# A change to a kernel

A Trainium2 kernel in raw Bass. Each change is traced through the code before it is run; then its result is given, and at the end why.

## The inputs

From the reference program:

~~~python
kernel_name = 'mk_prb_d1_jaxref_r4_0c5936'
_drawn_inputs = setup_inputs
def setup_inputs(seed: int=0):
    np.random.seed(seed)
    _w = jnp.asarray
    def _L0_attn_setup():
        import jax, jax.numpy as jnp
        import numpy as np
        HIDDEN = 512
        KEY = 512
        EPS = 1e-05
        key = jax.random.key(seed)
        k1, k2, k3 = jax.random.split(key, 3)
        B, S = (4, 512)
        x = jax.random.normal(k1, (B, S, HIDDEN), dtype=jnp.float32)
        bq = 1.0 / np.sqrt(HIDDEN)
        qkv = jax.random.uniform(k2, (HIDDEN, KEY * 3), minval=-bq, maxval=bq, dtype=jnp.float32)
        bo = 1.0 / np.sqrt(KEY)
        o_proj = jax.random.uniform(k3, (KEY, HIDDEN), minval=-bo, maxval=bo, dtype=jnp.float32)
        gamma = jnp.ones((HIDDEN,), dtype=jnp.float32)
        beta = jnp.zeros((HIDDEN,), dtype=jnp.float32)
        return {'x': x, 'qkv': qkv, 'o_proj': o_proj, 'gamma': gamma, 'beta': beta}
    _L0_attn_in = _L0_attn_setup()
    def _L0_ffn_setup():
        import jax, jax.numpy as jnp
        import numpy as np
        def _sparsify_2to4(h):
            B, S, I = h.shape
            g = h.reshape(B, S, I // 4, 4)
            a = jnp.abs(g)
            _, idx = jax.lax.top_k(a, 2)
            pos = jnp.arange(4)
            mask = (pos == idx[..., 0:1]) | (pos == idx[..., 1:2])
            return (g * mask.astype(g.dtype)).reshape(B, S, I)
        key = jax.random.key(seed)
        k1, k2, k3, k4 = jax.random.split(key, 4)
        B, S, H, I = (4, 512, 512, 2048)
        x = jax.random.normal(k1, (B, S, H), dtype=jnp.float32)
        w_gate = jax.random.normal(k2, (H, I), dtype=jnp.float32) / np.sqrt(H)
        w_up = jax.random.normal(k3, (H, I), dtype=jnp.float32) / np.sqrt(H)
        w_down = jax.random.normal(k4, (I, H), dtype=jnp.float32) / np.sqrt(I)
        return {'x': x, 'w_gate': w_gate, 'w_up': w_up, 'w_down': w_down}
    _L0_ffn_in = _L0_ffn_setup()
    _d = {'L0_attn_x': _L0_attn_in['x'], 'L0_attn_qkv': _L0_attn_in['qkv'], 'L0_attn_o_proj': _L0_attn_in['o_proj'], 'L0_attn_gamma': _L0_attn_in['gamma'], 'L0_attn_beta': _L0_attn_in['beta'], 'L0_ffn_w_gate': _L0_ffn_in['w_gate'], 'L0_ffn_w_up': _L0_ffn_in['w_up'], 'L0_ffn_w_down': _L0_ffn_in['w_down']}
    _x0 = _d['L0_attn_x']
    _d['L0_attn_x'] = jax.random.normal(jax.random.fold_in(jax.random.key(seed), 1), (1, 2048, 512), dtype=_x0.dtype)
    del _x0
    return _d
def setup_inputs(seed=0):
    import zlib
    import numpy as np
    out = dict(_drawn_inputs(seed))
    spreads = {'L0_attn_gamma': (1.0, 0.6), 'L0_attn_beta': (0.0, 0.526)}
    factors = {'L0_attn_qkv': 3.124, 'L0_attn_o_proj': 2.993}
    for name, (base, spread) in spreads.items():
        noise = np.random.default_rng([zlib.crc32(name.encode()), seed]).standard_normal(out[name].shape)
        drawn = base * np.exp(spread * noise) if base else spread * noise
        out[name] = jnp.asarray(drawn.astype(out[name].dtype))
    for name, factor in factors.items():
        out[name] = (out[name] * factor).astype(out[name].dtype)
    return out
~~~

## The kernel

This version passes the check below. Parts that the changes do not touch are left out, as marked.

~~~python
import concourse.bass as bass
from concourse import mybir
from contextlib import ExitStack
ALU = mybir.AluOpType
ACT = mybir.ActivationFunctionType
AX = mybir.AxisListType
F32 = mybir.dt.float32
F32R = mybir.dt.float32r
BF16 = mybir.dt.bfloat16
P = 128
W = 512
EPS = 1e-5
# ... lines 13 to 17 left out
def attention_ffn(nc, x, x_t, qkv_t, o_proj, gamma, beta, w_units, w_down, out):
    _, S, D = x.shape
    KT = D // P
    NT = S // P
    NCH = S // W
    TC = W // P
    G = 4
    NJ = w_down.shape[0] // (G * P)
    SCALE = float(D) ** -0.5
    assert D == W and KT == TC == NCH == G == NJ
# ... lines 28 to 34 left out
    row_stats_dram = nc.dram_tensor("row_stats", (NCH, 4, TC, P), F32, kind="Internal").ap()
    xn_dram = nc.dram_tensor("xn_t", (NCH, KT, P, W), F32, kind="Internal").ap()
# ... lines 37 to 39 left out
    N_Q = 2 * NQ
    ND = N_Q
# ... lines 42 to 46 left out
    xh_pre, xh, z, z_round, v = ([fills(kind, c) for c in range(NCH)] for kind in ("xh_pre", "xh", "z", "z_round", "v"))
    x_stats, x_rstd, x_scale, row_turn, row_copy, xw_load, row_store, row_spread, xt_load, xn_store = (
        [(kind, c, 0) for c in range(NCH)] for kind in ("x_stats", "x_rstd", "x_scale", "row_turn", "row_copy", "xw_load", "row_store",
                                                        "row_spread", "xt_load", "xn_store"))
    stat = [fills("stat", c) for c in range(NCH)]
    xn = [fills("xn", c)[0:2] for c in range(NCH)]
    exp = [("exp", n, 0) for n in range(NT)]
    hi, lo = ([fills(kind, m) for m in range(4)] for kind in ("split_hi", "split_lo"))
    steps = [step for k in range(3) for step in (hi[0][k], hi[1][k], lo[0][k], lo[1][k], qk_round[k])]
# ... lines 56 to 60 left out
    steps += [step for k in range(KT) for step in (*xh_pre[0][k + 1:k + 2], xh[0][k], z_round[0][k])]
    steps += [*vo, *stat[1][0:2], *z[0], *stat[1][2:4], x_stats[1], x_rstd[1], xw_load[3], v[0][0],
              ("scores", 0, 0), exp[0], x_scale[1], row_copy[1], v[0][1], row_turn[1], row_store[1], row_spread[1]]
    before = {3: [z_round[1][0]]}
# ... lines 65 to 86 left out
    def wide_units(c):
        whole = [*range(TC * c)]
        return whole[2 * TC:] + whole[:2 * TC] + [*range(TC * c, TC * (c + 1))]
    def wide_parts(c):
        own = TC * c
        return [(0,), (1,), *((u, u + 1) for u in range(2, own + TC, 2))]
# ... lines 93 to 95 left out
    def softmax(c, after, behind):
        last = len(wide_parts(c)) - 1
        order = [shift[c][0], exp_wide[c][0], *after.get(-1, []), shift[c][1], split[c][0], *after.get(0, []), shift[c][2], exp_wide[c][1]]
        for j in range(1, last + 1):
# ... lines 100 to 124 left out
    def score_spans(i):
        spans = [(keys[0], len(keys)) for keys in key_tiles(i)]
# ... lines 127 to 134 left out
    def unit_cols(c, u):
        return max(0, u - TC * c) * P
    def own_at(c, u):
        return sum(W - unit_cols(c, i) for i in range(TC * c, u))
# ... lines 139 to 148 left out
        elif kind in ("qk_weight", "vo_weight", "z", "v"):
            prod_no[kind, n, k] = len(prod_no)
            split_no[kind, n, k] = len(split_no)
    PROD_RING, TURN_RING, PT_RING = 4, 3, 2
    SUM_BANK = 1
    assert all(prod_no["v", c, 0] % PROD_RING == prod_no["z", c, 0] % PROD_RING == 0 for c in WIDE)
    with ExitStack() as ctx:
        def sem(name):
            return ctx.enter_context(nc.semaphore(name))
        KB = 1024
        base = (nc.sbuf_base + 31) // 32 * 32
        def at(name, offset, shape, dt):
            return nc.alloc_sbuf_tensor_at(name, shape, dt, offset=base + offset)
        bank = [ctx.enter_context(nc.psum_tensor(f"bank{b}", [P, W], F32)) for b in range(8)]
        prod_bank, turn_bank, o_bank = bank[0:4], bank[4:7], bank[7]
        def product_bank(no):
            return bank[no] if KT <= no < 2 * KT else prod_bank[no % PROD_RING]
        def products_ahead(no):
            return 0 if no < 2 * KT else no - 2 * KT + 1 if no < 3 * KT else no - PROD_RING + 1
        keys_all = [at(name, o * KB, [P, NCH * KT * W], F32R) for name, o in (("xT_hi", 0), ("xT_lo", 32))]
        xT_hi, xT_lo = ([wide[:, c * KT * W:(c + 1) * KT * W].rearrange("p (k w) -> p k w", w=W) for c in range(NCH)] for wide in keys_all)
        xt_raw = [[at(f"xt_raw{c}_{h}", o * KB, [P, 2, W], F32) for h, o in enumerate(pair)]
                  for c, pair in enumerate(((112, 116), (16, 20), (24, 28), (120, 124)))]
        xh_raw = [at(f"xh_raw{c}", (32 + 8 * c) * KB, [P, KT, W], F32) for c in range(NCH)]
        v_hi = [at(f"v_hi{c}", (64 + 8 * c) * KB, [P, TC, D], F32R) for c in range(NCH)]
        v_lo = [at(f"v_lo{c}", (96 + 8 * c) * KB, [P, TC, D], F32R) for c in range(NCH)]
# ... lines 175 to 180 stand in the diff
        first_raw = at("first_raw", 144 * KB, [P, 2, G * W], F32)
# ... lines 182 to 188 stand in the diff
                                                              ("max_rows", (116, 22), [P, TC, P])))
        sum_pair, max_all = ({c: at(f"{name}{c}", o[c - 2] * KB, shape, F32) for c in WIDE}
                             for name, o, shape in (("sum_pair", (136, 168), [P, 2, W]), ("max_all", (140, 172), [P, W])))
        rows_late = at("rows_late", 156 * KB, [P, 2, W], F32)
        rows_wide = at("rows_wide", 88 * KB, [P, 2, TC, P], F32)
        spread = [at(f"spread{c}", o * KB, [P, 4, W], F32) for c, o in enumerate((48, 24, 56, 88))]
        warm = at("warm", 160 * KB, [P, W], BF16)
        X_hi = [at(f"X_hi{o}", 8 * o * KB, [P, 2, W], F32R) for o in range(NOP)]
        X_lo = [at(f"X_lo{o}", (8 * o + 4) * KB, [P, 2, W], F32R) for o in range(NOP)]
        b12_apart, b22_apart, t1_apart = (at(name, 8 * o * KB, [P, 2, W], F32) for name, o in (("b12_apart", B11), ("b22_apart", T2), ("t1_apart", T3)))
        X_raw = [at(f"X_raw{o}", (8 * o + 4) * KB, [P, 2, W], F32) for o in range(NOP)]
        beats_a, beats_b = at("beats_a", 160 * KB, [P, 2, W], BF16), at("beats_b", 162 * KB, [P, 2, W], BF16)
        beats_c, pair_sum = at("beats_c", 164 * KB, [P, 2, W], BF16), at("pair_sum", 166 * KB, [P, 2, W], BF16)
        wset = [at("wset0", 128 * KB, [P, 4, 2, NOP, P], F32R), at("wset1", 64 * KB, [P, 4, 2, NOP, P], F32R)]
        wsum = [at("wsum0", 128 * KB, [P, 4, 2, NOP, P], F32), at("wsum1", 64 * KB, [P, 4, 2, NOP, P], F32)]
        wsum_early = at("wsum_early", 160 * KB, [P, 4, NOP, P], F32)
# ... lines 205 to 211 left out
        hs_lo = [at(f"hs_lo{r}", o * KB, [P, W], F32R) for r, o in enumerate((156, 158, 92, 94))]
        mag_apart = at("mag_apart", 144 * KB, [P, G, W], F32)
        last_at = ((0, 8, 32), (64, 72, 80))
        last_mag = [at(f"last_mag{i}", o[0] * KB, [P, G, W], F32) for i, o in enumerate(last_at)]
        last_hi = [at(f"last_hi{i}", o[1] * KB, [P, G, W], F32R) for i, o in enumerate(last_at)]
        last_lo = [[at(f"last_lo{i}_{r}", (o[2] + 2 * r) * KB, [P, W], F32R) for r in range(G)] for i, o in enumerate(last_at)]
# ... lines 218 to 220 left out
        def small(name, cols, dt=F32):
            o = small_end[0]
            n = 1
            for c in cols:
                n *= c
            small_end[0] += (4 * n + 31) // 32 * 32
            return at(name, o, [P, *cols], dt)
        ident, causal, causal_t = small("ident", [P]), small("causal", [P]), small("causal_t", [P])
# ... lines 229 to 233 left out
        radicand = small("radicand", [NCH, 2, TC])
        rows_turned_t = small("rows_turned_t", [P])
        row_stat = small("row_stat", [NCH, 4, TC, 1])
        one_rstd, neg_mean_rstd = small("one_rstd", [NT]), small("neg_mean_rstd", [NT])
        part_max = small("part_max", [2, NCH + 1])
        row_max, neg_max = small("row_max", [2]), small("neg_max", [2])
        row_sum, inv_sum = small("row_sum", [NT]), small("inv_sum", [NT])
        turned = [(xT_hi[2], xT_lo[2]), (xT_hi[3], xT_lo[3]), (v_hi[1], v_lo[1]), (v_hi[0], v_lo[0])]
        affine_loaded = sem("affine_loaded")
        xw_loaded, xt_loaded = [sem("xw0_loaded"), sem("xw1_loaded")], [sem(f"xt_loaded{c}") for c in range(NCH)]
        row_stat_stored, spread_loaded, spread0_loaded = sem("row_stat_stored"), sem("spread_loaded"), sem("spread0_loaded")
        xn_stored = [sem(f"xn_stored{c}") for c in range(NCH)]
# ... lines 246 to 255 left out
        xn_scaled, xn_ready = sem("xn_scaled"), [sem(f"xn_ready{c}") for c in range(NCH)]
        turn_full, turn_hi, turn_free = sem("turn_full"), sem("turn_hi"), sem("turn_free")
        prod_full, prod_hi, prod_free = sem("prod_full"), sem("prod_hi"), sem("prod_free")
        vec_step = sem("vec_step")
# ... lines 260 to 266 left out
        wide_full, wide_kept, max_folded = sem("wide_full"), sem("wide_kept"), sem("max_folded")
# ... lines 268 to 282 left out
        block = ctx.enter_context(nc.Block())
# ... lines 284 to 322 left out
        def raw_unit(c, u, lo=False):
            own = TC * c
            if u < min(own, 2 * TC):
                return (wide_lo if lo else wide_raw)[:, u, :]
            if u < own:
                return (more_lo if lo else more_raw)[:, u - 2 * TC, :]
            a = own_at(c, u)
            return (own_lo if lo else own_raw)[:, a:a + W - unit_cols(c, u)]
        def raw_part(c, j, lo=False):
            units, own = wide_parts(c)[j], TC * c
            u, n = units[0], len(units)
            if u < min(own, 2 * TC):
                return (wide_lo if lo else wide_raw)[:, u:u + n, :].rearrange("p u w -> p (u w)")
            if u < own:
                return (more_lo if lo else more_raw)[:, u - 2 * TC:u - 2 * TC + n, :].rearrange("p u w -> p (u w)")
            a, b = own_at(c, u), own_at(c, u + n)
            return (own_lo if lo else own_raw)[:, a:b]
        def hi_part(c, j):
            width = sum(W - unit_cols(c, u) for u in wide_parts(c)[j])
# ... lines 342 to 352 left out
        @block.sync
        def _(sp):
# ... lines 355 to 398 left out
            for kind, n, k in steps:
# ... lines 400 to 402 left out
                elif kind == "xt_load":
                    if n == 1:
                        sp.wait_ge(prod_full, prod_no["qk_weight", 0, KT - 1] + 1)
                    elif n == 2:
                        sp.wait_ge(xn_ready[1], 2)
                    else:
                        sp.wait_ge(stats_ready, NCH)
# ... lines 410 to 434 left out
                elif kind == "rows_load" and n >= NT - 2:
                    sp.wait_ge(prod_full, prod_no["v", NCH - 1, KT - 1] + 1)
                    sp.dma_start(row_slot(n), x_tiles[n]).then_inc(rows_loaded[n % 2], 16)
                elif kind == "X_load":
                    sp.wait_ge(wide_full, N_UNITS)
# ... lines 440 to 446 left out
                elif kind == "w_load":
                    sp.wait_ge(prod_full, len(prod_no))
# ... lines 449 to 512 left out
        @block.gpsimd
        def _(pool):
            nc.gpsimd.memset(ident[:], 0.0).then_inc(pool_step, 1)
            nc.gpsimd.memset(causal[:], 0.0).then_inc(pool_step, 1)
# ... lines 517 to 521 left out
            nc.gpsimd.affine_select(out=causal[:], in_=causal[:], compare_op=ALU.is_ge, fill=MASKED, base=0,
# ... lines 523 to 525 left out
            done = 4
            for kind, n, k in steps:
                if kind == "x_rstd":
                    own = slice(n * TC, (n + 1) * TC)
                    pool.wait_ge(stats_ready, n + 1)
                    var = mean_var[:, own, 1]
                    nc.gpsimd.tensor_scalar(radicand[:, n, 0, :], var, EPS, None, ALU.add).then_inc(pool_step, 1)
                    nc.gpsimd.tensor_scalar(radicand[:, n, 1, :], var, 1.0 + EPS, EPS * EPS, ALU.mult, ALU.add).then_inc(pool_step, 1)
                    done += 2
                    pool.wait_ge(pool_step, done)
                    nc.gpsimd.tensor_tensor(row_stat[:, n, 0:4:2, :, 0], radicand[:, n, :, :], neg_half[:], ALU.pow).then_inc(rstd_ready, 1)
        @block.tensor
        def _(pe):
            def three(dst, pairs, **flags):
                for n, ((l_hi, l_lo), (r_hi, r_lo)) in enumerate(pairs):
                    pe.matmul(dst, l_hi, r_hi, start=(n == 0 and flags.get("first", True)), stop=False)
# ... lines 542 to 547 stand in the diff
            def cols(t, k, a, b):
                return t[0][:, k, a:b], t[1][:, k, a:b]
            def product(kind, n, k, lhs, a, rhs, amid=0, other=None):
                pairs, dst = [(cols(lhs, q, a, a + P), cols(rhs, q, 0, W)) for q in range(KT)], bank_of_product(prod_no[kind, n, k])[:]
                if amid:
                    three(dst, pairs[:amid], last=False)
                    other(n)
                three(dst, pairs[amid:], first=(amid == 0)).then_inc(prod_full, 1)
            def keys_of(t, count, q):
                c, b = divmod(t, TC)
                if b + count <= TC:
                    return xT_hi[c][:, q, b * P:(b + count) * P], xT_lo[c][:, q, b * P:(b + count) * P]
                assert (c, b, count) == (0, TC - 1, 2)
                a, far = (c * KT + q) * W + b * P, KT * W - b * P
                hi, lo = (wide[:, a:a + 2 * far].rearrange("p (b w) -> p b w", w=far)[:, :, 0:P] for wide in keys_all)
                return hi, lo
# ... lines 564 to 569 stand in the diff
                three(dst, [(cols((zg_hi, zg_lo), q, a, a + P), keys_of(t, count, q)) for q in range(KT)]).then_inc(prod_full, 1)
            def row_bank_free(no):
                if no < TURN_RING:
                    pe.wait_ge(prod_free, 2 * KT)
            def turn_rows(n):
                c = 0 if n == 1 else n
                no = turn_no["row_turn", n]
                if no >= TURN_RING:
                    pe.wait_ge(turn_free, no - TURN_RING + 1)
                row_bank_free(no)
                pe.wait_ge(scale_ready, n + 1)
                pe.transpose(turn_bank[no % TURN_RING][0:(n + 1 - c) * 4 * TC, 0:P], row_stat[:, c:n + 1, :, :, :].rearrange("p c v t o -> p (c v t o)"),
                             ident[:]).then_inc(turn_full, 1)
            def turn_probs(n, g):
                no = turn_no["probs", n, g]
                dst_bank = turn_bank[no % TURN_RING]
# ... lines 586 to 588 left out
                for b, t in enumerate(key_tiles(n)[g]):
                    last = pe.transpose(dst_bank[:, b * P:(b + 1) * P], raw[:, n % 2, t * P:(t + 1) * P], ident[:])
                last.then_inc(turn_full, 1)
            def turn_head(n):
                pe.wait_ge(exp_ready, n + 1)
                for g in range(len(key_tiles(n))):
                    turn_probs(n, g)
            def attend_group(n, g):
                keys, slot = key_tiles(n)[g], group_no[n, g] % PT_RING
                pe.wait_ge(turn_free, turn_no["probs", n, g] + 1)
                three(attended_bank(n)[:], [((pT_hi[:, slot, b * P:(b + 1) * P], pT_lo[:, slot, b * P:(b + 1) * P]),
                                   (v_hi[g][:, b, :], v_lo[g][:, b, :])) for b, t in enumerate(keys)],
                      first=(g == 0), last=(g == len(key_tiles(n)) - 1)).then_inc(group_attended, 1)
            def wide_scores(c, u):
                t, a, seen = wide_units(c)[u], unit_cols(c, u), units_ahead[c]
                if u < PROD_RING:
                    pe.wait_ge(prod_free, prod_no["z", c, KT - 1] + 1 if c == WIDE[0] else prod_no["v", c - 1, KT - 1] + 1)
                    if c > WIDE[0] and u == SUM_BANK:
                        pe.wait_ge(sums_read, c - WIDE[0])
# ... lines 608 to 613 stand in the diff
                    last = pe.transpose(dst[:, b * P:(b + 1) * P], src(b), ident[:])
                last.then_inc(signal, 1)
            def turn_max(c):
                pe.wait_ge(rows_ready, TC * c)
                pe.wait_ge(turn_free, len(turn_no))
                pe.wait_ge(max_folded, c - WIDE[0] + 1)
                turn_four(bank[4], lambda b: max_one[c][:, b * P:(b + 1) * P], max_turned)
            def spread_max(c):
                pe.wait_ge(max_rows_ready, c - WIDE[0] + 1)
                turn_four(bank[5], lambda b: max_rows[c][:, b, :], max_spread)
            def turn_sums(c):
                if c == WIDE[-1]:
                    pe.wait_ge(prod_free, len(prod_no))
                else:
                    pe.wait_ge(prod_free, prod_no["v", c, KT - 1] + 1)
                pe.wait_ge(sums_ready, c - WIDE[0] + 1)
                turn_four(prod_bank[SUM_BANK], lambda b: sum_pair[c][:, 0, b * P:(b + 1) * P], sums_turned)
            def meet_values(c, j):
                pe.wait_ge(wide_ready, parts_ahead[c] + j + 1)
                a = 0
                for u in wide_parts(c)[j]:
                    t, skip = wide_units(c)[u], unit_cols(c, u)
                    hi, lo = hi_part(c, j)[:, a:a + W - skip], raw_unit(c, u, True)
                    a += W - skip
                    for b in range(skip // P, TC):
                        x = b * P - skip
                        last = three(bank[4 + b][:], [((hi[:, x:x + P], lo[:, x:x + P]), (v_hi[t // TC][:, t % TC, :], v_lo[t // TC][:, t % TC, :]))],
                                     first=(u == 0), last=(u == TC * c + b))
                        if u == TC * c + b:
                            last = last.then_inc(tile_met, 1)
                if j < len(wide_parts(c)) - 1:
                    last.then_inc(met, 1)
            def part(of, n, m, q, lhs, left, rhs, right):
                no = prod_no[of, n, m]
                first = q == 0 and left == right == 0
                if first and products_ahead(no):
                    pe.wait_ge(prod_free, products_ahead(no))
                return pe.matmul(product_bank(no)[:], lhs[left][:, q, m * P:(m + 1) * P], rhs[right][:, q, :],
                                 start=first, stop=(q == KT - 1 and right == 1))
            def whole_parts(of, n, q, lhs, rhs):
                for m in range(KT):
                    part(of, n, m, q, lhs, 0, rhs, 0)
                    part(of, n, m, q, lhs, 1, rhs, 0)
                    part(of, n, m, q, lhs, 0, rhs, 1).then_inc(prod_full, 1)
            def weight_round(of, q, left, right):
# ... lines 659 to 677 left out
                for m in range(KT):
                    last = part(of, 0, m, q, lhs, 0, rhs, 1)
                    if q == KT - 1:
                        last.then_inc(prod_full, 1)
            def z_round(n, q):
                lhs, rhs = (mu_hi, mu_lo), (xT_hi[n], xT_lo[n])
                pe.wait_ge(prod_free, prod_no["qk_weight", 0, KT - 1] + 1)
# ... lines 685 to 691 left out
                for m in range(KT):
                    if n == WIDE[-1] and q == 0:
                        pe.wait_ge(wide_kept, units_ahead[n] - PROD_RING + 1 + m)
# ... lines 695 to 707 left out
            for kind, n, k in steps:
# ... lines 709 to 716 left out
                elif kind == "x_turn":
                    pe.wait_ge(prod_free, 2)
                    for i in range(2):
                        pe.wait_ge(rows_wide_ready, i + 1)
                        for t in range(TC):
                            last = pe.transpose(bank[i][:, t * P:(t + 1) * P], rows_wide[:, i, t, :], ident[:])
                        last.then_inc(rows_turned, 1)
                elif kind == "v":
                    pe.wait_ge(prod_free, prod_no["vo_weight", 0, KT - 1] + 1)
                    pe.wait_ge(xh_ready, KT * (n + 1))
                    if n == WIDE[-1]:
                        pe.wait_ge(wide_kept, N_UNITS - PROD_RING + 1 + k)
                        product(kind, n, k, (xT_hi[n], xT_lo[n]), k * P, (vo_hi, vo_lo), *((3, turn_max), (2, spread_max), (), ())[k])
                        continue
                    product(kind, n, k, (xT_hi[n], xT_lo[n]), k * P, (vo_hi, vo_lo))
                elif kind == "scores":
                    pe.wait_ge(prod_free, prod_no["z", n // TC, KT - 1] + 1)
# ... lines 734 to 737 left out
                elif kind == "attend":
                    if n >= 1:
                        pe.wait_ge(rows_ready, n)
                    else:
                        pe.wait_ge(prod_free, 2 * KT)
                    pe.wait_ge(prod_free, prod_no["v", n // TC, n % TC] + 1)
# ... lines 744 to 751 left out
                elif kind == "meet":
                    u = wide_parts(n)[k][-1]
                    if u >= TC * n:
                        pe.wait_ge(prod_free, prod_no["v", n, u - TC * n] + 1)
# ... lines 756 to 758 left out
            pe.wait_ge(prod_free, len(prod_no))
            pe.wait_ge(turn_free, len(turn_no))
            def block_product(m, n, w_op, x_op, dst, first):
                for kt in range(2):
# ... lines 763 to 766 left out
                    last = pe.matmul(dst[:], u[:, 1, :], x_hi, start=False, stop=(kt == 1), skip_group_check=True)
                last.then_inc(full[m], 1)
            def gate_up(n):
                X, Y, Z = bank[0:2], bank[2:4], bank[4:6]
# ... lines 771 to 815 left out
            def bank_free(i, t):
                no, last = TC * i + t, N_Q - 1
# ... lines 818 to 820 left out
                elif i == ND - 3:
                    if t == 2:
                        pe.wait_ge(silu_ready, 4 * last + 1)
                    else:
                        pe.wait_ge(hid_ready, 4 * last + 1)
                elif i == ND - 1:
                    if t == 0:
                        pe.wait_ge(silu_ready, 4 * last + 3)
                    elif t == 1:
                        pe.wait_ge(hid_ready, 4 * last + 3)
                    else:
                        pe.wait_ge(summed[t - 2], 2 * last + 2)
            def down_part(i, t, r):
# ... lines 834 to 838 left out
                last = pe.matmul(dst, s_lo, d_h, start=False, stop=(r == G - 1 and i != ND - 3))
                if r == G - 1:
                    last.then_inc(down_full, 1)
            def last_part(dst, r, a):
# ... lines 843 to 847 left out
                last = pe.matmul(dst, s_lo, d_h, start=False, stop=(r == G - 1))
                if r == G - 1:
                    last.then_inc(down_full, 1)
# ... lines 851 to 888 left out
        @block.scalar
        def _(act):
# ... lines 891 to 895 left out
            def probs_hi(n, g):
# ... lines 897 to 901 left out
                nc.scalar.copy(pT_hi[:, gno % PT_RING, 0:width], turn_bank[no % TURN_RING][:, 0:width]).then_inc(turn_hi, 1)
            def operands_hi(q, m):
# ... lines 904 to 906 left out
                nc.scalar.copy(wset[q % 2][:, m, 0, :, :], sums_at(q, m)).then_inc(w_hi, 1)
            def down_hi(j, some=range(2)):
                for h in some:
                    act.wait_ge(dw_loaded[h], 16 * (j + 1))
                    nc.scalar.copy(dw_at(j)[:, h, 0, :, :], dw_raw_at(j)[:, h, 1, :, :]).then_inc(dw_hi, 1)
            def X_halves(p, some):
                for o in some:
# ... lines 914 to 929 left out
                    nc.scalar.copy(X_hi[o][:], (t1_apart if p and o == T1 else X_raw[o])[:]).then_inc(X_hi_ready, 1)
            act.dma_start(w_raw(0, 0)[:, 0:P], qkv_tiles[0, 0][:, 0:P]).then_inc(left_quarter_loaded, 16)
            for kind, n, k in steps:
                if kind == "split_hi" and (n, k) in ((0, 0), (1, 1)):
                    pass
                elif kind == "split_hi" and (n, k) == (1, 0):
                    act.wait_ge(w_loaded[1][0], 16)
                    nc.scalar.copy(turned[1][0][:, 0, 0:W // 2], w_raw(1, 0)[:, 0:W // 2]).then_inc(w_hi_ready[1], 1)
                elif kind == "split_hi":
                    act.wait_ge(w_loaded[n][k], 16)
                    nc.scalar.copy(turned[n][0][:, k, :], w_raw(n, k)).then_inc(w_hi_ready[n], 1)
                elif kind == "xh":
# ... lines 942 to 948 left out
                    nc.scalar.activation(xT_hi[n][:, k, :], xh_raw[n][:, k, :], ACT.Identity, bias=beta_t[:, k:k + 1]).then_inc(xh_hi_ready, 1)
                elif kind == "x_turn":
                    act.wait_ge(rows_turned, 2)
                    for i in range(2):
                        nc.scalar.copy(spread[0][:, 2 + i, :], bank[i][:]).then_inc(rows_kept, 1)
                elif kind in ("qk_weight", "vo_weight", "z") or (kind == "v" and n < NCH - 1) or kind == "v_keep":
                    kind = "v" if kind == "v_keep" else kind
                    no = prod_no[kind, n, k]
                    dst = {"qk_weight": mu_hi, "vo_weight": vo_hi, "z": zg_hi, "v": v_hi[n]}[kind]
                    act.wait_ge(prod_full, no + 1)
                    if (kind, n, k) == ("v", 2, 0):
                        act.wait_ge(stats_ready, 3)
                    if (kind, n, k) == ("v", NCH - 1, 0):
                        act.wait_ge(xn_ready[n], 2)
                    nc.scalar.copy(dst[:, k, :], product_bank(no)[:]).then_inc(prod_hi, 1)
                elif kind == "w_hi":
                    operands_hi(n, k)
                elif kind == "rows_store" and n < OLD:
                    act.wait_ge(rows_ready, n + 1)
                    act.dma_start(resid_dram[n], rows[:, n % 2, :]).then_inc(resid_stored, 16)
                elif kind == "rows_load" and 2 <= n < OLD + 2:
                    act.wait_ge(resid_stored, 16 * (n - 1))
                    act.dma_start(rows[:, n % 2, :], x_tiles[n]).then_inc(rows_loaded[n % 2], 16)
                elif kind == "head":
                    for g in range(len(key_tiles(n))):
                        probs_hi(n, g)
                elif kind == "exp":
# ... lines 976 to 982 stand in the diff
                        act.wait_ge(prod_full, prod_no["z", NCH - 1, KT - 1] + 1)
                    nc.scalar.copy(max_all[n][:], bank[5][:]).then_inc(max_kept, 1)
                elif kind == "exp_wide":
                    act.wait_ge(shifted, parts_ahead[n] + k + 1)
                    nc.scalar.activation(raw_part(n, k), raw_part(n, k), ACT.Exp, scale=SCALE).then_inc(exp_made, 1)
                elif kind == "split":
                    act.wait_ge(exp_made, parts_ahead[n] + k + 1)
                    if k >= 3:
                        act.wait_ge(met, met_ahead[n] + k - 1)
                    nc.scalar.copy(hi_part(n, k), raw_part(n, k)).then_inc(wide_hi_ready, 1)
                elif kind == "X_hi":
                    X_halves(0, X_ORDER[n:n + 1])
            def snapshot(m, n, fill, src, dst, wait_hid, wait_hs):
                act.wait_ge(full[m], FILLS * n + fill)
                if wait_hid:
# ... lines 998 to 1000 left out
                nc.scalar.copy(dst[:], src[:]).then_inc(kept[m], 1)
            def magnitude(i, r):
                nc.scalar.activation(mag_at(i)[:, r, :], unit_of(down_half[i], r)[:], ACT.Abs).then_inc(mag_ready, 1)
            def kept_hi(i, some=range(G)):
                if i == ND - 3:
                    act.wait_ge(down_full, TC * i)
                for r in some:
                    act.wait_ge(picked, G * i + r + 1)
                    nc.scalar.copy(hs_hi_at(i)[:, r, :], unit_of(down_half[i], r)[:]).then_inc(hs_hi_ready, 1)
# ... lines 1010 to 1106 left out
        @block.vector
        def _(dve):
            made, inverse_made = [0], {}
            def step(ins):
                made[0] += 1
                ins.then_inc(vec_step, 1)
                return made[0]
# ... lines 1114 to 1119 left out
            def sums(q, some=(0, 1, 2, 3)):
# ... lines 1121 to 1124 left out
                nc.vector.tensor_tensor(s1, s3, a22, ALU.add).then_inc(w_step, 1)
# ... lines 1126 to 1139 left out
            def row_step(n):
                slot = row_slot(n)
                dve.wait_ge(rows_loaded[n % 2], 16 * (n // 2 + 1))
                rows_scaled = step(nc.vector.tensor_scalar(slot, slot, one_rstd[:, n:n + 1], neg_mean_rstd[:, n:n + 1], ALU.mult, ALU.add))
                dve.wait_ge(vec_step, inverse_made[n])
                dve.wait_ge(vec_step, rows_scaled)
# ... lines 1146 to 1149 left out
                nc.vector.scalar_tensor_tensor(out=slot, in0=attended_bank(n)[:], scalar=inv_sum[:, n:n + 1], in1=slot,
                                               op0=ALU.mult, op1=ALU.add).then_inc(rows_ready, 1)
            def X_sum(dst, a, b):
                nc.vector.tensor_tensor(dst[:], a[:], b[:], ALU.subtract).then_inc(X_summed, 1)
            def X_lo_half(p, i):
                o = X_order(p)[i]
                dve.wait_ge(X_hi_ready, NOP * p + i + 1)
                src = t1_apart if p and o == T1 else X_raw[o]
                nc.vector.tensor_tensor(X_lo[o][:], src[:], X_hi[o][:].bitcast(F32), ALU.subtract).then_inc(X_ready, 1)
# ... lines 1159 to 1172 left out
                dve.wait_ge(full[1], FILLS * (NQ - 1) + F_P4)
                X_sum(X_raw[T4], X_raw[B21], X_raw[T2])
            wide_done, sums_done = {}, {}
            def largest(c, u):
                own, seen, half = TC * c, units_ahead[c], max_pair[c]
                if u < own:
                    if u % 2 == 0 or u == 1:
                        return
                    pair = raw_part(c, u // 2 + 1)
                    dve.wait_ge(wide_kept, seen + u + 1)
                    if u == 3:
                        first_two = wide_raw[:, 0:2, :].rearrange("p u w -> p (u w)")
                        wide_done[c] = step(nc.vector.tensor_tensor(two_halves(half), first_two, pair, ALU.max))
                    else:
                        dve.wait_ge(vec_step, wide_done[c])
                        wide_done[c] = step(nc.vector.tensor_tensor(two_halves(half), two_halves(half), pair, ALU.max))
# ... lines 1189 to 1194 stand in the diff
            def shift_part(c, j):
                if j == 0:
                    dve.wait_ge(max_kept, c - WIDE[0] + 1)
                units = wide_parts(c)[j]
                if units[0] < TC * c:
                    n = len(units)
                    block = raw_part(c, j).rearrange("p (u w) -> p u w", w=W)
                    nc.vector.tensor_tensor(block, block, max_all[c][:].rearrange("p (o w) -> p o w", o=1).broadcast_to((P, n, W)),
                                            ALU.subtract).then_inc(shifted, 1)
                    return
                for u in units:
                    last = nc.vector.tensor_tensor(raw_unit(c, u), raw_unit(c, u), max_all[c][:, unit_cols(c, u):W], ALU.subtract)
                last.then_inc(shifted, 1)
            def add_part(c, j):
                sums, units = sum_pair[c], wide_parts(c)[j]
                dve.wait_ge(exp_made, parts_ahead[c] + j + 1)
                if j < 2:
                    sums_done[c] = step(nc.vector.tensor_copy(sums[:, j, :], raw_part(c, j)))
                    return
                dve.wait_ge(vec_step, sums_done[c])
                if units[0] < TC * c:
                    sums_done[c] = step(nc.vector.tensor_tensor(two_halves(sums), two_halves(sums), raw_part(c, j), ALU.add))
                    return
                for u in units:
                    half = sums[:, u % 2, unit_cols(c, u):W]
                    sums_done[c] = step(nc.vector.tensor_tensor(half, half, raw_unit(c, u), ALU.add))
# ... lines 1221 to 1228 left out
            for kind, n, k in steps:
# ... lines 1230 to 1244 left out
                elif kind == "stat":
# ... lines 1246 to 1249 left out
                    stats_made = step(nc.vector.bn_stats(stats[:, k, :], xw[n % 2][:, k, :]))
                elif kind == "x_stats":
                    dve.wait_ge(vec_step, stats_made)
                    for t in range(TC):
                        last = nc.vector.bn_aggr(mean_var[:, n * TC + t, :], stats[:, t, :])
                    last.then_inc(stats_ready, 1)
                elif kind == "x_scale":
                    dve.wait_ge(rstd_ready, n + 1)
                    own = slice(n * TC, (n + 1) * TC)
                    mean, rstd = mean_var[:, own, 0], row_stat[:, n, 0, :, 0]
                    nc.vector.scalar_tensor_tensor(out=row_stat[:, n, 1, :, 0], in0=mean, scalar=-1.0, in1=rstd, op0=ALU.mult, op1=ALU.mult)
                    nc.vector.tensor_scalar(one_rstd[:, own], rstd, 1.0, None, ALU.add)
                    nc.vector.scalar_tensor_tensor(out=neg_mean_rstd[:, own], in0=mean, scalar=-1.0, in1=rstd, op0=ALU.mult, op1=ALU.mult)
# ... lines 1263 to 1269 left out
                elif kind == "xh_pre":
# ... lines 1271 to 1278 left out
                    part, src, gain = xh_raw[n][:, k, :], xt_raw[n][k // 2][:, k % 2, :], gamma_t[:, k:k + 1]
                    scale_row, shift_row = spread[n][:, 2, :], spread[n][:, 3, :]
                    done = step(nc.vector.scalar_tensor_tensor(out=part, in0=src, scalar=gain, in1=scale_row, op0=ALU.mult, op1=ALU.mult))
                    dve.wait_ge(vec_step, done)
                    nc.vector.scalar_tensor_tensor(out=part, in0=shift_row, scalar=gain, in1=part, op0=ALU.mult,
                                                   op1=ALU.add).then_inc(xh_scaled, 1)
                elif kind == "xn":
# ... lines 1286 to 1288 left out
                    done = step(nc.vector.tensor_tensor(t[:], t[:], row_over(n, 0), ALU.mult))
                    dve.wait_ge(vec_step, done)
                    nc.vector.tensor_tensor(t[:], t[:], row_over(n, 1), ALU.add).then_inc(xn_ready[n], 1)
# ... lines 1292 to 1302 left out
                elif kind == "xh":
                    dve.wait_ge(xh_hi_ready, KT * n + k + 1)
                    nc.vector.scalar_tensor_tensor(out=xT_lo[n][:, k, :], in0=xh_raw[n][:, k, :], scalar=beta_t[:, k:k + 1],
                                                   in1=xT_hi[n][:, k, :].bitcast(F32), op0=ALU.add, op1=ALU.subtract).then_inc(xh_ready, 1)
                elif kind in ("qk_weight", "vo_weight", "z") or (kind == "v" and n < NCH - 1) or kind == "v_keep":
                    kind = "v" if kind == "v_keep" else kind
                    no = prod_no[kind, n, k]
                    dst_hi, dst_lo = {"qk_weight": (mu_hi, mu_lo), "vo_weight": (vo_hi, vo_lo), "z": (zg_hi, zg_lo),
# ... lines 1311 to 1313 left out
                        dve.wait_ge(xn_stored[0 if n == 2 else n], 32)
                    nc.vector.tensor_tensor(dst_lo[:, k, :], product_bank(no)[:], dst_hi[:, k, :].bitcast(F32),
                                            ALU.subtract).then_inc(prod_free, 1)
                elif kind == "scores":
                    spans, slot, parts = score_spans(n), n % 2, 0
                    if n >= 2:
                        dve.wait_ge(exp_ready, n - 1)
                    for g, (first, count) in enumerate(spans):
                        no = prod_no[kind, n, g]
                        src = prod_bank[no % PROD_RING]
                        dve.wait_ge(prod_full, no + 1)
                        full_w = count * P - (P if g == len(spans) - 1 else 0)
                        if full_w:
                            last = nc.vector.tensor_scalar(raw[:, slot, first * P:first * P + full_w], src[:, 0:full_w], 1.0, None, ALU.mult,
                                                           ALU.max, accum_out=part_max[:, slot, parts:parts + 1])
                            parts += 1
# ... lines 1330 to 1336 stand in the diff
                    done = step(nc.vector.reduce_max(row_max[:, slot:slot + 1], part_max[:, slot, 0:parts + 1], AX.X))
                    dve.wait_ge(vec_step, done)
                    nc.vector.tensor_scalar(neg_max[:, slot:slot + 1], row_max[:, slot:slot + 1], -SCALE, None,
                                            ALU.mult).then_inc(max_ready, 1)
                elif kind == "head":
                    for g in range(len(key_tiles(n))):
                        probs_lo(n, g)
                    inverse_made[n] = step(nc.vector.reciprocal(inv_sum[:, n:n + 1], row_sum[:, n:n + 1]))
                elif kind == "block_sum":
                    b11, b12, b22, b21 = blocks_of(0)
                    for c in (0, 1):
                        dve.wait_ge(xn_stored[c], 32)
                    nc.vector.tensor_tensor(b11[:], b12[:], b11[:], ALU.subtract).then_inc(block_summed, 1)
                    dve.wait_ge(block_summed, 1)
                    nc.vector.tensor_tensor(b12[:], b22[:], b12[:], ALU.subtract).then_inc(block_summed, 1)
                    dve.wait_ge(block_summed, 2)
# ... lines 1353 to 1357 left out
                elif kind == "max_fold":
                    dve.wait_ge(vec_step, wide_done[n])
                    nc.vector.tensor_tensor(max_one[n][:], max_pair[n][:, 0, :], max_pair[n][:, 1, :], ALU.max).then_inc(max_folded, 1)
                elif kind == "max_turn":
                    dve.wait_ge(max_turned, n - WIDE[0] + 1)
                    done = step(nc.vector.reduce_max(wide_max[:], bank[4][:].rearrange("p (b k) -> p b k", k=P), AX.X))
                    dve.wait_ge(vec_step, done)
# ... lines 1365 to 1368 left out
                elif kind == "split":
                    add_part(n, k)
                    dve.wait_ge(wide_hi_ready, parts_ahead[n] + k + 1)
                    dve.wait_ge(vec_step, sums_done[n])
                    nc.vector.tensor_tensor(raw_part(n, k, True), raw_part(n, k), hi_part(n, k).bitcast(F32), ALU.subtract).then_inc(wide_ready, 1)
                    if k == len(wide_parts(n)) - 1:
                        nc.vector.tensor_tensor(sum_pair[n][:, 0, :], sum_pair[n][:, 0, :], sum_pair[n][:, 1, :], ALU.add).then_inc(sums_ready, 1)
                elif kind == "sum_turn":
                    dve.wait_ge(sums_turned, n - WIDE[0] + 1)
                    own = slice(n * TC, (n + 1) * TC)
                    nc.vector.reduce_sum(row_sum[:, own], prod_bank[SUM_BANK][:].rearrange("p (b k) -> p b k", k=P), AX.X).then_inc(sums_read, 1)
                    dve.wait_ge(sums_read, n - WIDE[0] + 1)
                    done = step(nc.vector.reciprocal(inv_sum[:, own], row_sum[:, own]))
                    for t in range(n * TC, (n + 1) * TC):
                        inverse_made[t] = done
# ... lines 1384 to 1387 left out
            def add_sum(m, n, src, fill, dst, snaps):
                dve.wait_ge(full[m], FILLS * n + fill)
                dve.wait_ge(kept[m], 3 * n + snaps)
                nc.vector.tensor_tensor(dst[:], src[:], dst[:], ALU.add).then_inc(summed[m], 1)
# ... lines 1392 to 1402 left out
            def add_down(i, t):
# ... lines 1404 to 1408 left out
                nc.vector.tensor_tensor(acc[:, tile, :], down_bank(i, t)[:], acc[:, tile, :], ALU.add).then_inc(added, 1)
# ... lines 1410 to 1418 left out
            def count_beats(i):
                picks = i * PICK
                dve.wait_ge(pick_step, picks + 4)
                nc.vector.tensor_tensor(pair_sum[:], beats_b[:], beats_c[:], ALU.add).then_inc(pick_step, 1)
                dve.wait_ge(pick_step, picks + 5)
                nc.vector.tensor_tensor(beats_b[:, 0, :], beats_b[:, 0, :], beats_c[:, 1, :], ALU.add).then_inc(pick_step, 1)
                nc.vector.tensor_tensor(beats_b[:, 1, :], beats_b[:, 1, :], beats_c[:, 0, :], ALU.add).then_inc(pick_step, 1)
                dve.wait_ge(pick_step, picks + 7)
                nc.vector.tensor_tensor(pair_sum[:, 0, :], pair_sum[:, 0, :], beats_a[:, 0, :], ALU.add).then_inc(pick_step, 1)
                nc.vector.tensor_tensor(pair_sum[:, 1, :], pair_sum[:, 1, :], beats_a[:, 0, :], ALU.subtract).then_inc(pick_step, 1)
                nc.vector.tensor_tensor(beats_b[:, 0, :], beats_a[:, 1, :], beats_b[:, 0, :], ALU.subtract).then_inc(pick_step, 1)
                nc.vector.tensor_tensor(beats_b[:, 1, :], beats_b[:, 1, :], beats_a[:, 1, :], ALU.add).then_inc(pick_step, 1)
# ... lines 1431 to 1579 left out
            for k, a in enumerate((0, W // 2)):
                dve.wait_ge(down_full, TC * ND + k)
                nc.vector.tensor_tensor(acc[:, tile, a:a + W // 2], last_halves[k], acc[:, tile, a:a + W // 2], ALU.add).then_inc(added, 1)
# ... lines 1583 to 1614 left out
~~~

## The check

Each version is built for the chip and then run in the instruction-level simulator with its race detector on. The run must end, and the outputs must be finite and agree with the reference within bounds. A version can fail by a data race, a semaphore race, a deadlock, NaN or inf, wrong values, a read of memory that it has not written, or a refusal by the build. The simulator fills memory that was never written with NaN and refuses most reads of bytes that still belong to an earlier tile.

## Change 1, to the kernel above

~~~diff
--- before.py
+++ after.py
@@ -175,6 +175,8 @@
         mu_hi, mu_lo = at("mu_hi", 128 * KB, [P, KT, W], F32R), at("mu_lo", 136 * KB, [P, KT, W], F32R)
         vo_hi, vo_lo = at("vo_hi", 144 * KB, [P, KT, W], F32R), at("vo_lo", 152 * KB, [P, KT, W], F32R)
         zg_hi, zg_lo = at("zg_hi", 160 * KB, [P, KT, W], F32R), at("zg_lo", 168 * KB, [P, KT, W], F32R)
+        keys_both = at("keys_both", 0, [P, 2, NCH * KT * W], F32R)
+        zg_both = at("zg_both", 160 * KB, [P, 2, KT * W], F32R)
         raw = at("raw", 176 * KB, [P, 2, G * W], F32)
         rows = at("rows", 192 * KB, [P, 2, W], F32)
         pT_hi, pT_lo = at("pT_hi", 196 * KB, [P, PT_RING, W], F32R), at("pT_lo", 200 * KB, [P, PT_RING, W], F32R)
@@ -182,7 +184,8 @@
         xw = [at(f"xw{i}", o * KB, [P, TC, D], F32) for i, o in enumerate((80, 120))]
         wide_raw, wide_lo = at("wide_raw", 176 * KB, [P, 2 * TC, W], F32), at("wide_lo", 176 * KB, [P, 2 * TC, W], F32R)
         more_raw, more_lo = at("more_raw", 48 * KB, [P, TC, W], F32), at("more_lo", 48 * KB, [P, TC, W], F32R)
-        own_raw, own_lo = at("own_raw", 196 * KB, [P, 5 * W // 2], F32), at("own_lo", 196 * KB, [P, 5 * W // 2], F32R)
+        OWN_W = 5 * W // 2
+        own_raw, own_lo = at("own_raw", 196 * KB, [P, OWN_W + P], F32), at("own_lo", 196 * KB, [P, 5 * W // 2], F32R)
         wide_hi = {c: at(f"wide_hi{c}", o * KB, [P, 2, 2 * W], F32R) for c, o in ((2, 128), (3, 160))}
         max_pair, max_one, max_rows = ({c: at(f"{name}{c}", o[c - 2] * KB, shape, F32) for c in WIDE}
                                        for name, o, shape in (("max_pair", (112, 16), [P, 2, W]), ("max_one", (118, 20), [P, W]),
@@ -542,6 +545,16 @@
                     pe.matmul(dst, l_hi, r_lo, start=False, stop=False)
                     last = pe.matmul(dst, l_lo, r_hi, start=False, stop=(n == len(pairs) - 1 and flags.get("last", True)))
                 return last
+            def narrow(bank_of, pairs):
+                both, own = bank_of[:, 0:2 * P].rearrange("p (h w) -> p h w", w=P), bank_of[:, 0:P]
+                for n, (l_hi, l_lo, r_both) in enumerate(pairs):
+                    if n < len(pairs) - 1:
+                        pe.matmul(both, l_hi, r_both, start=(n == 0), stop=False)
+                        pe.matmul(own, l_lo, r_both[:, 0, :], start=False, stop=False)
+                    else:
+                        pe.matmul(own, l_lo, r_both[:, 0, :], start=False, stop=False)
+                        last = pe.matmul(both, l_hi, r_both, start=False, stop=True)
+                return last
             def bank_of_product(no):
                 pe.wait_ge(prod_free, products_ahead(no))
                 return product_bank(no)
@@ -564,6 +577,9 @@
             def score_product(n, g):
                 t, count = score_spans(n)[g]
                 no, a = prod_no["scores", n, g], n % TC * P
+                if n == 0:
+                    narrow(bank_of_product(no), [(*cols((zg_hi, zg_lo), q, 0, P), keys_both[:, :, q * W:q * W + P]) for q in range(KT)]).then_inc(prod_full, 1)
+                    return
                 dst = bank_of_product(no)[:, 0:count * P]
                 if t // TC != (t + count - 1) // TC:
                     dst = dst.rearrange("p (b w) -> p b w", w=P)
@@ -608,6 +624,9 @@
                 else:
                     pe.wait_ge(wide_kept, seen + u - PROD_RING + 1)
                 keys = [(hi[:, :], lo[:, :]) for hi, lo in (keys_of(t, 1, q) for q in range(KT))]
+                if W - a == P:
+                    narrow(prod_bank[u % PROD_RING], [(*keys[q], zg_both[:, :, q * W + a:(q + 1) * W]) for q in range(KT)]).then_inc(wide_full, 1)
+                    return
                 three(prod_bank[u % PROD_RING][:, 0:W - a], [(keys[q], (zg_hi[:, q, a:W], zg_lo[:, q, a:W])) for q in range(KT)]).then_inc(wide_full, 1)
             def turn_four(dst, src, signal):
                 for b in range(TC):
@@ -976,7 +995,10 @@
                     exponentials(n)
                 elif kind == "wide":
                     act.wait_ge(wide_full, units_ahead[n] + k + 1)
-                    nc.scalar.copy(raw_unit(n, k), prod_bank[k % PROD_RING][:, 0:W - unit_cols(n, k)]).then_inc(wide_kept, 1)
+                    if W - unit_cols(n, k) == P:
+                        nc.scalar.copy(own_raw[:, OWN_W - P:OWN_W + P], prod_bank[k % PROD_RING][:, 0:2 * P]).then_inc(wide_kept, 1)
+                    else:
+                        nc.scalar.copy(raw_unit(n, k), prod_bank[k % PROD_RING][:, 0:W - unit_cols(n, k)]).then_inc(wide_kept, 1)
                 elif kind == "max_keep":
                     act.wait_ge(max_spread, n - WIDE[0] + 1)
                     if n == WIDE[0]:
@@ -1189,6 +1211,9 @@
                     return
                 block, a = raw_unit(c, u), unit_cols(c, u)
                 dve.wait_ge(wide_kept, seen + u + 1)
+                if W - a == P:
+                    whole = step(nc.vector.tensor_tensor(block, block, own_raw[:, OWN_W:OWN_W + P], ALU.add))
+                    dve.wait_ge(vec_step, whole)
                 masked = step(nc.vector.tensor_tensor(block[:, 0:P], block[:, 0:P], causal_t[:], ALU.add))
                 dve.wait_ge(vec_step, masked)
                 wide_done[c] = step(nc.vector.tensor_tensor(half[:, u % 2, a:W], half[:, u % 2, a:W], block, ALU.max))
@@ -1330,7 +1355,12 @@
                             if g < len(spans) - 1:
                                 last.then_inc(prod_free, 1)
                     diagonal = raw[:, slot, n * P:(n + 1) * P]
-                    nc.vector.tensor_tensor(diagonal, src[:, full_w:full_w + P], causal[:], ALU.add).then_inc(prod_free, 1)
+                    if n == 0:
+                        done = step(nc.vector.tensor_tensor(diagonal, src[:, 0:P], causal[:], ALU.add))
+                        dve.wait_ge(vec_step, done)
+                        nc.vector.tensor_tensor(diagonal, src[:, P:2 * P], diagonal, ALU.add).then_inc(prod_free, 1)
+                    else:
+                        nc.vector.tensor_tensor(diagonal, src[:, full_w:full_w + P], causal[:], ALU.add).then_inc(prod_free, 1)
                     dve.wait_ge(prod_free, prod_no[kind, n, len(spans) - 1] + 1)
                     done = step(nc.vector.reduce_max(part_max[:, slot, parts:parts + 1], diagonal, AX.X))
                     dve.wait_ge(vec_step, done)
~~~

### Trace

1. The hunks, in order:
   - New names `keys_both` (offset 0, [P,2,8192] F32R) and `zg_both` (160 KB, [P,2,2048] F32R).
   - `own_raw` grows from 1280 to 1408 columns at 196 KB; `own_lo` stays at 1280.
   - New `narrow` on the tensor queue writes columns 0:256 of one bank.
   - `score_product` for n = 0 uses `narrow`, `prod_full` +1.
   - `wide_scores` uses it where `W - a == P`, `wide_full` +1.
   - The scalar `wide` copy takes 256 columns for that unit, `wide_kept` +1.
   - `largest` adds the second half into the first, one more `vec_step`.
   - The vector `scores` branch for n = 0 does two adds, `prod_free` +1 on the second.

2. Do the new names lie on the right bytes? `keys_all` puts xT_hi at 0 and xT_lo at 32 KB, each 4·4·512·4 = 32768 bytes. `keys_both` has a row half of 8192 elements = 32768 bytes, so half 0 is xT_hi and half 1 is xT_lo. Chunk 0, block q sits at q·512, which is what `keys_both[:, :, q * W:q * W + P]` names: xT_hi[0][:,q,0:128] and xT_lo[0][:,q,0:128]. For `zg_both` a half is 2048·4 = 8 KB: 160 is zg_hi, 168 is zg_lo. Both match.

3. Are those bytes written first under another name? xT_hi is written by the scalar `xh` activation, xT_lo by the vector `xh` step, zg_hi and zg_lo by the product evacuations, all as F32R tensors. The old `three` read the same ranges: (hi,hi), (hi,lo), (lo,hi) with the same keys and queries. The new first read of a lo half comes one matmul earlier on the same queue, after the same waits. For z, `wide_scores` waits `prod_free` on z at u < 4, and the vector engine raises it after writing zg_lo. Ordered. The Trainium skill does not say that an F32R operand must be read under the name it was written with.

4. Is `narrow` arithmetically complete? For n = 0..2: `both` accumulates l_hi·[r_hi | r_lo] into 0:128 and 128:256, then `own` adds l_lo·r_hi into 0:128. For n = 3 the order swaps, ending with `both`, stop=True. Columns 0:128 hold Σ(hi·hi + lo·hi), columns 128:256 hold Σ hi·lo. Their sum is the three-term product.

5. Are the written-bits right? Only the first matmul has `start`, and it covers all 256 columns, so every later one finds set bits and adds. The Trainium skill's PSUM page says a first matmul clears the bits of the whole bank on its quadrants; nothing else is open in that bank, since reuse waits on `prod_free` or `wide_kept`. The closing matmul also covers the whole 256 columns, so no part of the group stays unclosed.

6. Operand legality: the moving operand is [P, 2, 128], 256 columns, with steps 8192 or 2048, under a 16-bit step. Output is 256 fp32 columns = 1 KiB, in one bank. `keys_of` already returns such a three-dimensional moving operand for a span that crosses chunks. The stationary operand is 128 columns.

7. Score row 0 by hand. The last span holds the diagonal; n = 0 has only key tile 0, so `spans` is one of count 1 and `full_w` = 128 − 128 = 0. The `tensor_scalar` is skipped, `parts` = 0. First add: src[:,0:128] + causal into raw[:,0,0:128], step, wait. Second: src[:,128:256] + diagonal, `prod_free` +1. Each has one PSUM input; the skill's limit for the vector engine is one. Could the bank be released between the adds? No: the increment hangs on the second, and the first was waited for. `prod_free` still rises once for this product. The max then waits `prod_free` at that product's number + 1.

8. Which wide units meet `W - a == P`? `unit_cols` is 0 below own, then 0, 128, 256, 384. Only u = 4c + 3 gives 128: u = 11 for c = 2, u = 15 for c = 3. Both use bank 3. A middle trip, u = 9, has width 384 and keeps the old path. The scalar test `W - unit_cols(n, k) == P` picks the same units.

9. Where does the copy land? `own_at(2, 11)` = 512 + 384 + 256 = 1152, and OWN_W − P = 1280 − 128 = 1152. So 1152:1408 receives the 256 columns: first half at `raw_unit`, second at 1280:1408, the range `largest` reads. c = 3 gives the same numbers.

10. What do the new 512 bytes overlap? They run from 201 KB to 201.5 KB. pT_lo starts at 200 KB, 2 KB a slot, so this is slot 0, columns 256:384. Could a probability group still use it? The old copy of this unit already wrote 200.5 to 201 KB, slot 0 columns 128:256. A group wide enough to reach columns 256:384 also covers 128:256, and its attend reads b = 1 before b = 2 on the same queue. Matmuls complete in program order by the skill, and the scalar copy follows `wide_full`. An attend issued later would already have conflicted on the old bytes; one issued earlier is finished. Closed by the column subset.

11. Other owners of 201 to 201.5 KB: `rows` ends at 196, pT_hi at 200, `wide_raw` at 192. Feed-forward buffers in lines 205 to 211 are left out, so nothing is concluded about them. `w_load` waits for all products, and `X_load` for `wide_full` at N_UNITS; where the latter lands is visible only for the X slots, counted from offset 0.

12. Can the chunk 3 copy overwrite 1280:1408 before chunk 2's add reads it? The chunk 2 add precedes `max_fold` on the vector queue, which waits `wide_done`. `turn_max`, `max_keep` and `exp_wide` for chunk 2 follow that. Whether chunk 3's wide steps come after those is in unprinted schedule lines, but first-half bytes 1152:1280 are reread by shift, exp and split of chunk 2 later still, so the old ordering needs more than the new read does.

13. `largest` at u = 11: wait `wide_kept`, add halves, wait, mask, wait, then max. Every read after a write has a `vec_step` wait. Later readers use `raw_part(c, last)` = own columns 896:1280, or `raw_unit` inside it, the completed sum. The extra steps shift `vec_step` only through `made`, and all targets are taken from returned counts.

14. Masking order changes only rounding: unmasked entries add 0, and masked ones stay dominated by the fill. Local names `whole`, `block` and `done` are set before each use.

15. Nothing found leads to a fault. The riskiest access is the scalar write to 201–201.5 KB; it is closed by the copy after `wide_full` and by every reader of slot 0's columns 256:384 also reading 128:256. What remains open is an unprinted buffer there. The forecast is a pass.

Verdict before the run: it passes the check (chance of passing: 86 in 100).

### Result

The version read memory that it had not written, or went out of bounds.

~~~text
RuntimeError: Attempt to read data for sbuf tensor keys_both_77 (id: 34) accessed memory that's potentially conflicting with
  - xT_hi_49 (line 161, 
~~~

## Trying a fix

The message refuses a read through `keys_both` (77 is its suffix, 34 its id) because bytes of it conflict with `xT_hi_49`, allocated at line 161 by `keys_all`. The change allocates `keys_both` at offset 0 over `xT_hi` (0 KB) and `xT_lo` (32 KB), but nothing writes through it: the `xh` steps write both halves through the old names. The addresses in trace step 2 are right; the ownership is not, so step 3 dismissed the deciding question. The only reader is `score_product` at n = 0. `zg_both` repeats the slip over `zg_hi` and `zg_lo`, read by `wide_scores` at width 128. A repair must give writers and readers one tensor. Making the old names views of the pair does this at the allocations, keeps every address and leaves all accesses as written.

~~~diff
--- before.py
+++ after.py
@@ -166,5 +166,6 @@
         def products_ahead(no):
             return 0 if no < 2 * KT else no - 2 * KT + 1 if no < 3 * KT else no - PROD_RING + 1
-        keys_all = [at(name, o * KB, [P, NCH * KT * W], F32R) for name, o in (("xT_hi", 0), ("xT_lo", 32))]
+        keys_both = at("keys_both", 0, [P, 2, NCH * KT * W], F32R)
+        keys_all = [keys_both[:, h, :] for h in range(2)]
         xT_hi, xT_lo = ([wide[:, c * KT * W:(c + 1) * KT * W].rearrange("p (k w) -> p k w", w=W) for c in range(NCH)] for wide in keys_all)
         xt_raw = [[at(f"xt_raw{c}_{h}", o * KB, [P, 2, W], F32) for h, o in enumerate(pair)]
@@ -175,7 +176,6 @@
         mu_hi, mu_lo = at("mu_hi", 128 * KB, [P, KT, W], F32R), at("mu_lo", 136 * KB, [P, KT, W], F32R)
         vo_hi, vo_lo = at("vo_hi", 144 * KB, [P, KT, W], F32R), at("vo_lo", 152 * KB, [P, KT, W], F32R)
-        zg_hi, zg_lo = at("zg_hi", 160 * KB, [P, KT, W], F32R), at("zg_lo", 168 * KB, [P, KT, W], F32R)
-        keys_both = at("keys_both", 0, [P, 2, NCH * KT * W], F32R)
         zg_both = at("zg_both", 160 * KB, [P, 2, KT * W], F32R)
+        zg_hi, zg_lo = (zg_both[:, h, :].rearrange("p (k w) -> p k w", w=W) for h in range(2))
         raw = at("raw", 176 * KB, [P, 2, G * W], F32)
         rows = at("rows", 192 * KB, [P, 2, W], F32)
~~~

Every write of the keys and of z now goes through the tensor that `narrow` reads, so no foreign name owns those bytes. Offsets, sizes and semaphore counts stay the same. The risks are a left-out use that needs a tensor handle instead of a view, a conflict test that takes the whole span between the two halves, and faults the first one hid: the partial-width accumulation in `narrow`, or the 512 extra bytes of `own_raw`. A pass is likelier than not. Chance of passing: 77 in 100.

The patched version passed the check.

The run confirms that one tensor per pair closes the refusal, and that `narrow` and the larger `own_raw` pass; it was not run on a chip. The `zg_both` half was not tested alone. The patch gives up nothing of the change, but the program reads the same bytes as before, so only the check is quieted.

## Why change 1 failed

The rule comes from the stated check and the message: for most reads, bytes are read through the tensor that wrote them. Before change 1 the key matmuls read views of `keys_all`, the tensors that the `xh` steps wrote, and z was read through `zg_hi` and `zg_lo` themselves. By the code, a chip would read the same bytes under either version; only the checker objects.

The trace in hindsight. Step 3 went wrong. It asked the right question, "Are those bytes written first under another name?", named the tensors that do the writing, and then settled the matter by the order of the accesses and by the chip pages. Neither decides it. The check does: it "refuses most reads of bytes that still belong to an earlier tile". Step 3 is also too wide where it says that `wide_scores` waits for z at u < 4: the printed wait names z only for `c == WIDE[0]`, and for chunk 3 it names v of chunk 2. Change 1 touches neither wait, and this is not the fault.

What would have shown it is the separate `at(...)` call for `keys_both`, with no write through that name anywhere in the diff. Step 2's address match, though correct, proved the overlap, not the ownership.

Step 15 is wrong too: it calls the `own_raw` write the riskiest access and reports no fault. The patched version keeps that growth and passes.

To carry over. When a change adds a second allocation over live bytes so that two buffers can be read as one operand, look for a write through the new name before its first read. Under this checker matching addresses are not enough: for most reads the bytes must be written through the tensor that reads them, and making the old names views of that tensor is one way to get this.
